# A change to a kernel

A Trainium2 kernel in raw Bass. Each change is traced through the code before it is run; then its result is given, and at the end why.

## The inputs

From the reference program:

~~~python
kernel_name = 'mk_flamingo_gated_d1_seqx_r4_0e168e'
~~~

The reference program's inputs, by name, type and shape:

~~~text
x: float32 [4, 1024, 256]
ctx_1024: float32 [4, 77, 256]
mask_BxS2_if1: int32 [4, 77]
g_xattn: float32 [1]
g_ffn: float32 [1]
L0_xattn_Wq: float32 [256, 256]
L0_xattn_Wk: float32 [256, 256]
L0_xattn_Wv: float32 [256, 256]
L0_xattn_Wo: float32 [256, 256]
L0_ffn_Wr: float32 [48, 256]
L0_ffn_W1: float32 [48, 4, 256, 256]
L0_ffn_b1: float32 [48, 4, 256]
L0_ffn_W2: float32 [48, 4, 256, 64]
L0_ffn_b2: float32 [48, 4, 64]
~~~

## The kernel

This version passes the check below. Parts that the changes do not touch are left out, as marked.

~~~python
from contextlib import ExitStack
import concourse.bass as bass
from concourse import mybir
F32 = mybir.dt.float32
BF16 = mybir.dt.bfloat16
I32 = mybir.dt.int32
U32 = mybir.dt.uint32
ALU = mybir.AluOpType
ACT = mybir.ActivationFunctionType
AX = mybir.AxisListType
one = bass.ds
P = 128
B, N, D = 4, 1024, 256
NK = 77
H, DK = 16, 16
DV = DK + 1
E, S, M, KO = 48, 4, 256, 64
KC = D // P
TOK = B * N
NT = TOK // P
CAP = int(1.5 * TOK / E)
EPS = 1e-5
HH = H // KC
FLAT = HH * NK
BANKS = ((0, 4), (4, 10), (10, 16))
CH = 124
NCH = -(-FLAT // CH)
HALF = N // 2
G2 = 64
LP = G2 + E
LT = 4
GT = LT // 2
NG = NT // LT
NL = 2 * NG
GB = NG // B
SORT = CAP.bit_length() - 1
ROUNDS = CAP // 8
RS = ROUNDS // LT
STEPS = NG * LT
W = 8
LOOPS = E // W
NM = S * 2
MASKED = -1e30
TAKEN = -3e38
GROUPS = ((0, 4), (4, 8), (8, 10))
PIECES = (((0, 4),), ((4, 8), (8, 10)), ((10, 16),))
FEW, MANY = 4, 6
TLAG, SLAG, DLAG, OLAG, GLAG = 1, 2, 3, 4, 5
FIRST_PAIR, LAST_PAIR = 4, NT // 2
PICK = GLAG + LT
META = 6
AHEAD = 3
V_BIAS = 3
V_CTX = V_BIAS + B + KC
V_KEYS = V_CTX + HH
V_VALUES = V_KEYS + 2 * B
V_BLOCKS = V_VALUES + KC * NCH
V_PARAMS = V_BLOCKS + 2
C_IDENT, C_SHIFTED, C_HEADS, C_ALL = 2, 4, 7, 14
C_MERGE = C_ALL + 16
A_GATE = 1
A_KEYS = A_GATE + HH
MERGE_LIM, MERGE_PLACE, MERGE_SUM = 21, 49, 52
def chunk(i):
    a = CH * i
    n = min(CH, FLAT - a)
    return a, n, a // NK, (a + n - 1) // NK - a // NK + 1
def there(k, lag):
    return not isinstance(k, int) or 0 <= k - lag < NT
def past(t, back):
    return not isinstance(t, int) or t >= back
def apart(eng, s, value):
    value = value if isinstance(value, int) else eng.to_reg(value)
    eng.wait_ge(s["ready"], 1)
    return value
def sort_stage(dve, a, b, n, w):
    av, bv = (t[:, 0:n * CAP].rearrange("p (m t w) -> p m t w", t=2, w=w) for t in (a, b))
    return (dve.tensor_tensor(bv[:, :, 0, :], av[:, :, 0, :], av[:, :, 1, :], ALU.max),
            dve.tensor_tensor(bv[:, :, 1, :], av[:, :, 0, :], av[:, :, 1, :], ALU.min))
def build(nc, x, ctx_in, mask, g_xattn, g_ffn, Wq, Wk, Wv, Wo, Wr, W1, b1, W2, b2, out):
    normed = nc.dram_tensor("normed", [TOK, D], F32, kind="Internal").ap()
    table = nc.dram_tensor("table", [E * NL * CAP, 2], F32, kind="Internal").ap()
    out_rows = out.rearrange("b n d -> (b n) d")
    with ExitStack() as ctx:
        def sb(name, shape, dt=F32):
            return ctx.enter_context(nc.sbuf_tensor(name, shape, dt))
        score_ps = ctx.enter_context(nc.psum_tensor("score_ps", [P, 4, 512], F32))
        bank = [ctx.enter_context(nc.psum_tensor(f"bank{i}", [P, 512], F32)) for i in range(4)]
# ... lines 89 to 93 left out
        s = {n: ctx.enter_context(nc.semaphore(n)) for n in names}
        x_in = [ctx.enter_context(nc.semaphore(f"x_in{i}")) for i in range(2 * B)]
        x2_stored = [ctx.enter_context(nc.semaphore(f"x2_stored{i}")) for i in range(2)]
        w_in = [ctx.enter_context(nc.semaphore(f"w_in{i}")) for i in range(W)]
        meta_in = [ctx.enter_context(nc.semaphore(f"meta_in{i}")) for i in range(W)]
        xg_in = [ctx.enter_context(nc.semaphore(f"xg_in{i}")) for i in range(4)]
        xall = sb("xall", [P, NT, D])
        wq, wk, wv, wo = (sb(n, [P, KC, D]) for n in ("wq", "wk", "wv", "wo"))
        kblk = sb("kblk", [P, B * KC, FLAT])
        vblk = sb("vblk", [CH, B, KC * NCH, 3 * DV])
        wrT = sb("wrT", [P, KC, E])
        b1T = sb("b1T", [P, E * S, 2])
        mask_col = sb("mask_col", [NK, B], I32)
        keep_col = sb("keep_col", [NK, B])
        bias_tab = sb("bias_tab", [P, 2 * B, NK], BF16)
        ident = sb("ident", [P, P])
        ident16 = sb("ident16", [P, P], BF16)
        head_of = sb("head_of", [P, HH])
        minus_half = sb("minus_half", [P, 1])
# ... lines 113 to 115 left out
        xn = sb("xn", [P, 2, D])
# ... lines 117 to 124 left out
        b1_sb = early_p[0:2 * E, B * H * DV:B * H * DV + 2 * M].rearrange("p (a m) -> p a m", a=2)
        wr_sb = early_p[0:E, B * H * DV + 2 * M:B * H * DV + 2 * M + D]
        shifted = early_p[0:NK, B * H * DV + 2 * M + D:B * H * DV + 2 * M + D + 2 * CH + NK]
        after = B * D + KC * B * NK
        row_bias, mask_f = (early_t[:, after + i * B * NK:after + (i + 1) * B * NK].rearrange("p (b k) -> p b k", b=B)
                            for i in range(2))
        mask_row = mask_f.bitcast(I32)
        top = sb("top", [P, 2, H])
        den = sb("den", [P, 2, H])
        o_sb = sb("o_sb", [P, 2, D])
        oT = sb("oT", [P, 2, KC, P])
        x2 = sb("x2", [P, 2, D])
        x2T = sb("x2T", [P, 2, KC, P])
        ln1 = [sb(f"ln1_{n}", [P, 2, w]) for n, w in (("st", 6), ("mv", 2), ("var", 1), ("rstd", 2))]
        ln2 = [sb(f"ln2_{n}", [P, 2, w]) for n, w in (("st", 6), ("mv", 2), ("var", 1), ("rstd", 2))]
        logit = sb("logit", [LP, GB * GT * P])
        work = sb("work", [LP, GT * P])
        m8 = sb("m8", [LP, 2, RS, 8])
        i8 = sb("i8", [LP, 2, RS, 8], U32)
        lval = sb("lval", [LP, NG, CAP])
# ... lines 145 to 174 left out
        def take(n):
            at[0] += n
            return free[:, at[0] - n:at[0]]
# ... lines 178 to 185 left out
        xt_ps, q_psum = bank[2][:, 0:D], bank[2][:, D:2 * D]
        ot_ps, y_psum = bank[3][:, 0:D], bank[3][:, D:2 * D]
        pv_psum, lg_psum = score_ps[:, 3, 0:H * DV], score_ps[:, 0, 512 - P:]
        h_psum = [score_ps[:, 2 * v:2 * v + 2, :].rearrange("p a (m t) -> p (a m) t", t=P) for v in range(2)]
        def block_ps(q):
            c, i = divmod(q, NCH)
            _, n, _, nh = chunk(i)
            starts = [0, 0]
            for m in range(i):
                starts[m // 3] += B * DV * chunk(m)[3]
            a = starts[i // 3]
            return score_ps[0:n, 2 * c + i // 3, a:a + B * DV * nh].rearrange("p (b w) -> p b w", b=B)
        block = ctx.enter_context(nc.Block())
        @block.sync
        def _(sp):
            def load_x(b, u):
                sp.dma_start(xpairs[:, 4 * b:4 * b + 4, u, :],
                             x[b, u * HALF:(u + 1) * HALF, :].rearrange("(j p) d -> p j d", p=P)
                             ).then_inc(x_in[2 * b + u], 16)
            def load_weights(e, i):
                sp.dma_start(w1[i][:], W1[one(e, 1)][0].rearrange("s (p c) m -> p s c m", c=KC)).then_inc(w_in[i], 16)
                sp.dma_start(w2[i][:], W2[one(e, 1)][0].rearrange("s (p c) k -> p s c k", c=2)).then_inc(w_in[i], 16)
                sp.dma_start(b2r[i][:], b2[one(e, 1)].rearrange("a s k -> a (s k)").broadcast_to([P, D])
                             ).then_inc(w_in[i], 16)
            def store_normed(b, j, u):
                sp.wait_ge(s["x2_ready"], 8 * b + 2 * j + u + 1)
                sp.dma_start(normed[one((8 * b + j + 4 * u) * P, P)], x2[:, u, :]).then_inc(x2_stored[u], 16)
            sp.dma_start(ctx_sb, ctx_in.rearrange("b k d -> k b d")).then_inc(s["ctx_in"], 16)
            load_x(0, 0)
# ... lines 215 to 220 left out
            with sp.Fori(0, B) as b:
# ... lines 222 to 224 left out
                for u in range(2):
                    sp.dma_start(out[one(b, 1)][0][u * HALF:(u + 1) * HALF].rearrange("(j p) d -> p j d", p=P),
                                 xpairs[:, one(4 * b, 4), u, :]).then_inc(s["out_stored"], 16)
            with sp.Fori(1, LOOPS) as it:
                for i in range(W):
# ... lines 230 to 234 left out
        def _(pool):
            made = [0]
            def make(ins):
                made[0] += 1
                ins.then_inc(s["consts"], 1)
                pool.wait_ge(s["consts"], made[0])
            def affine(t, compare, fill, base, pattern, channel):
                make(pool.affine_select(out=t, in_=t, compare_op=compare, fill=fill, base=base, pattern=pattern,
                                        channel_multiplier=channel))
# ... lines 244 to 254 left out
            make(pool.tensor_copy(ident16[:], ident[:]))
            pool.wait_ge(s["v_prep"], V_BIAS)
            for b in range(B):
                make(pool.affine_select(out=bias_tab[:, 2 * b, :], in_=row_bias[:, b, :], compare_op=ALU.is_ge,
# ... lines 259 to 267 left out
            make(pool.tensor_copy(base_f[0:E], base_i[0:E]))
            for t in (both, lim, wz, counts, cuts, run):
                make(pool.memset(t[:], 0.0))
            make(pool.tensor_copy(both[0:E], ident[0:E, 0:E]))
            make(pool.tensor_copy(both[G2:LP], ident[0:E, 0:E]))
            assert made[0] == C_MERGE
            def rstd(t, u, ln, ready, mid, done):
                _, mv, var, to = ln
                pool.wait_ge(s[ready], apart(pool, s, t + 1))
                pool.tensor_scalar(var[:, u, :], mv[:, u, 1:2], EPS, None, ALU.add).then_inc(s[mid], 1)
                pool.wait_ge(s[mid], 2 * t + 1)
                pool.tensor_tensor(to[:, u, 0:1], var[:, u, :], minus_half[:], ALU.pow).then_inc(s[mid], 1)
                pool.wait_ge(s[mid], apart(pool, s, 2 * t + 2))
                pool.tensor_scalar(to[:, u, 1:2], mv[:, u, 0:1], to[:, u, 0:1], -1.0, ALU.mult, ALU.mult
                                   ).then_inc(s[done], 1)
            def file(q, v):
                pool.wait_ge(s["places"], RS * q + RS)
                pool.tensor_copy(lval_by_step[:, one(q, 1), :], m8[:, v:v + 1].rearrange("p a r w -> p a (r w)")
                                 ).then_inc(s["filed"], 1)
                pool.tensor_copy(lidx_by_step[:, one(q, 1), :], i8[:, v:v + 1].rearrange("p a r w -> p a (r w)")
                                 ).then_inc(s["filed"], 1)
            def step(k, u):
                if there(k, 0):
                    rstd(k, u, ln1, "aggr1", "var1", "rstd1")
                if past(k, PICK + 1):
                    file(k - PICK - 1, (u + PICK + 1) % 2)
                if there(k, OLAG):
                    rstd(k - OLAG, (u + OLAG) % 2, ln2, "aggr2", "var2", "rstd2")
            for k in range(PICK + 1):
                step(k, k % 2)
            with pool.Fori((PICK + 1) // 2, LAST_PAIR) as n:
                for u in range(2):
                    step(2 * n + u, u)
            for k in range(NT, NT + GLAG):
                step(k, k % 2)
# ... lines 303 to 308 left out
            pool.tensor_tensor(ids_f, lidx[:], listbase[:].rearrange("p (l a) -> p l a", a=1)
                               .broadcast_to([LP, NG, CAP]), ALU.add).then_inc(s["ids_done"], 1)
            pool.wait_ge(s["ids_done"], 1)
            pool.tensor_copy(tab[:, :, :, 0].bitcast(U32), ids_f).then_inc(s["ids_done"], 1)
            def gather_meta(e, i):
                pool.tensor_copy(pick[:, i:i + 1], slot_of[:, one(e, 1)]).then_inc(s["picked"], 1)
                pool.wait_ge(s["picked"], apart(pool, s, e + 1))
                pool.indirect_dma_start(meta[:, i, :], None, table,
                                        bass.IndirectOffsetOnAxis(ap=pick[:, i:i + 1], axis=0)
                                        ).then_inc(meta_in[i], 16)
            def gather_tokens(e, uses, i):
                pool.wait_ge(meta_in[i], apart(pool, s, 16 * uses + 16))
                if past(e, 4):
                    pool.wait_ge(s["xg_ps"], apart(pool, s, e - 3))
                pool.indirect_dma_start(xg[i % 4], None, normed,
                                        bass.IndirectOffsetOnAxis(ap=meta[:, i, 0:1].bitcast(U32), axis=0)
                                        ).then_inc(xg_in[i % 4], 16)
            def scatter(e, i):
                pool.wait_ge(s["yo_ready"], apart(pool, s, e + 1))
                if past(e, 1):
                    pool.wait_ge(s["scattered"], apart(pool, s, 16 * e))
                pool.indirect_dma_start(out_rows, bass.IndirectOffsetOnAxis(ap=meta[:, i, 0:1].bitcast(U32), axis=0),
                                        yo[:, i % 2, :], None, compute_op=ALU.add).then_inc(s["scattered"], 16)
            def expert(it, i, last):
                e = W * it + i
                if not last or i + AHEAD < W:
                    gather_tokens(e + AHEAD, it + (i + AHEAD) // W, (i + AHEAD) % W)
                scatter(e, i)
                if not last or i + META < W:
                    gather_meta(e + META, (i + META) % W)
            pool.wait_ge(s["slots_ready"], 1)
            pool.wait_ge(s["table_stored"], 32)
            for u in range(2):
                pool.wait_ge(x2_stored[u], 16 * NT // 2)
            pool.wait_ge(s["out_stored"], 16 * 2 * B)
            for e in range(AHEAD):
# ... lines 345 to 358 left out
        def _(dve):
            prep = [0]
            def link(ins):
                prep[0] += 1
                ins.then_inc(s["v_prep"], 1)
                dve.wait_ge(s["v_prep"], prep[0])
            link(dve.memset(bank[1][:], 0.0))
            dve.wait_ge(s["small_in"], 16 * 6)
            link(dve.tensor_scalar(keep_col[:], mask_col[:], 0.0, None, ALU.not_equal))
            link(dve.tensor_scalar(row_bias, mask_row, 0.0, MASKED, ALU.is_equal, ALU.mult))
            for b in range(B):
                link(dve.tensor_copy(bias_tab[:, 2 * b + 1, :], row_bias[:, b, :]))
            dve.wait_ge(s["p_prep"], 1)
            for c in range(KC):
                link(dve.tensor_copy(ctxT[:, c, :], score_ps[:, c, 0:B * NK]))
            assert prep[0] == V_CTX
            dve.wait_ge(s["p_prep"], 2)
            dve.wait_ge(s["consts"], C_HEADS)
            keys = kblk[:].rearrange("p (b c) (h k) -> p b c h k", c=KC, h=HH)
            for h in range(HH):
                link(dve.tensor_scalar(keys[:, :, 0, h, :], score_ps[:, 2, 0:B * NK].rearrange("p (b k) -> p b k", b=B),
                                       head_of[:, h:h + 1], None, ALU.mult))
            dve.wait_ge(s["p_prep"], 3)
            for b in range(B):
                link(dve.tensor_scalar(vaug[:, b, :, 0:DK], bank[b][0:NK, 0:D].rearrange("p (h d) -> p h d", h=H),
                                       keep_col[:, b:b + 1], None, ALU.mult))
                link(dve.tensor_copy(vaug[:, b, :, DK:DV],
                                     keep_col[:, b:b + 1].broadcast_to([NK, H])))
            assert prep[0] == V_VALUES
            dve.wait_ge(s["p_prep"], 4)
            for q in range(KC * NCH):
                _, n, _, nh = chunk(q % NCH)
                link(dve.tensor_copy(vblk[0:n, :, q, 0:nh * DV], block_ps(q)))
            dve.wait_ge(s["p_prep"], 5)
            link(dve.tensor_copy(wrT[:], bank[2][:, 0:KC * E].rearrange("p (c e) -> p c e", c=KC)))
            link(dve.tensor_copy(b1T[:].rearrange("p n c -> p c n"),
                                 bank[3][:, 0:2 * E * S].rearrange("p (c n) -> p c n", c=2)))
            assert prep[0] == V_PARAMS
            dve.wait_ge(s["a_prep"], A_GATE)
            def load_logits(g):
                dve.wait_ge(s["lg_sb"], LT * g + LT)
                dve.wait_ge(s["taken"], ROUNDS * g + 1)
                dve.tensor_copy(work[:].rearrange("p (a c) -> p a c", a=1), logit_by_group[:, one(g % GB, 1), :]
                                ).then_inc(s["loaded"], 1)
            def most_of(q, v, rr, first=False):
                if first:
                    dve.wait_ge(s["loaded"], apart(dve, s, q // LT + 3))
                else:
                    dve.wait_ge(s["taken"], apart(dve, s, RS * q + rr + 1))
                if rr == 0:
                    dve.wait_ge(s["filed"], apart(dve, s, 2 * q + 2))
                dve.max(m8[:, v, rr, :], work[:]).then_inc(s["eight"], 1)
            def places_of(q, v, rr):
                dve.wait_ge(s["eight"], apart(dve, s, RS * q + rr + 1))
                dve.max_index(i8[:, v, rr, :], m8[:, v, rr, :], work[:]).then_inc(s["places"], 1)
            def take_out(q, v, rr):
                dve.wait_ge(s["places"], apart(dve, s, RS * q + rr + 1))
                dve.match_replace(work[:], m8[:, v, rr, :], work[:], TAKEN).then_inc(s["taken"], 1)
            def step(k, u):
# ... lines 418 to 438 left out
                                      top[:, v, FEW:].rearrange("p (q h a) -> p q h a", q=2, a=1)
                                      .broadcast_to([P, 2, MANY, NK]), ALU.subtract).then_inc(s["s_sub"], 1)
                    dve.tensor_tensor(p[:, 0:FEW, :], few, top[:, v, 0:FEW].rearrange("p (h a) -> p h a", a=1)
                                      .broadcast_to([P, FEW, NK]), ALU.subtract).then_inc(s["s_sub"], 1)
                if picking:
                    places_of(q, vq, 0)
                if there(k, 0):
                    if isinstance(k, int) and k < 2:
                        dve.wait_ge(x_in[k], 16)
                    dve.bn_stats(ln1[0][:, u % 2, :], xall[:, one(k, 1), :]).then_inc(s["stat1"], 1)
                if picking:
                    take_out(q, vq, 0)
                if there(k, 0):
                    dve.wait_ge(s["stat1"], apart(dve, s, k + 1))
                    dve.bn_aggr(ln1[1][:, u % 2, :], ln1[0][:, u % 2, :]).then_inc(s["aggr1"], 1)
                if picking:
                    most_of(q, vq, 1)
                    places_of(q, vq, 1)
                    take_out(q, vq, 1)
                    most_of(q, vq, 2)
                t, v = k - DLAG, (u + DLAG) % 2
                if there(k, DLAG):
                    pv = pv_psum.rearrange("p (h d) -> p h d", d=DV)
                    inverse = den[:, v, :].rearrange("p (h a) -> p h a", a=1)
                    dve.wait_ge(s["pv_ps"], t + 1)
                    dve.reciprocal(inverse, pv[:, :, DK:DV]).then_inc(s["den_done"], 1)
                if picking:
                    places_of(q, vq, 2)
                if there(k, DLAG):
# ... lines 468 to 470 left out
                    dve.tensor_tensor(o_sb[:, v, :].rearrange("p (h d) -> p h d", d=DK), pv[:, :, 0:DK],
                                      inverse.broadcast_to([P, H, DK]), ALU.mult).then_inc(s["o_ready"], 1)
                if picking:
                    take_out(q, vq, 2)
                    most_of(q, vq, 3)
                t, v = k - OLAG, (u + OLAG) % 2
                if there(k, OLAG):
                    dve.wait_ge(s["y_ps"], t + 1)
                    dve.scalar_tensor_tensor(out=xall[:, one(t, 1), :], in0=y_psum.rearrange("p (a d) -> p a d", a=1),
                                             scalar=gate[:, 0:1], in1=xall[:, one(t, 1), :], op0=ALU.mult,
                                             op1=ALU.add).then_inc(s["x1_ready"], 1)
                if picking:
                    places_of(q, vq, 3)
                if there(k, OLAG):
                    dve.wait_ge(s["x1_ready"], apart(dve, s, t + 1))
                    dve.bn_stats(ln2[0][:, v, :], xall[:, one(t, 1), :]).then_inc(s["stat2"], 1)
                if picking:
                    take_out(q, vq, 3)
                if there(k, OLAG):
                    dve.wait_ge(s["stat2"], apart(dve, s, t + 1))
                    dve.bn_aggr(ln2[1][:, v, :], ln2[0][:, v, :]).then_inc(s["aggr2"], 1)
            for k in range(3 * LT):
                if k == 2:
                    for i in range(2, 2 * B):
                        dve.wait_ge(x_in[i], 16)
                step(k, k % LT)
            with dve.Fori(3, NT // LT) as n:
                for u in range(LT):
                    step(LT * n + u, u)
            for k in range(NT, NT + GLAG):
                step(k, k % LT)
# ... lines 502 to 534 left out
            def then(ins, more=False):
                merged[0] += 1
                ins.then_inc(s["merge"], 1)
                if not more:
                    dve.wait_ge(s["merge"], merged[0])
            dve.wait_ge(s["premerge"], ordered[0])
            dve.wait_ge(s["filed"], 2 * STEPS + 4)
            dve.wait_ge(s["consts"], C_MERGE)
            then(dve.tensor_tensor(sort_a, ahead_b[:, 0:CAP], lval[:, NG - 1, ::-1], ALU.max))
            for stage in range(SORT):
# ... lines 545 to 559 left out
            def by_list(t, half):
                return t[:].rearrange("p k (b u h) -> p k b u h", b=B, u=2)[:, :, :, half, :]
            def of_half(t, half):
                return t[G2 * half:G2 * half + E].rearrange("p k (b h) -> p k b h", b=B)
# ... lines 564 to 566 left out
            def sums(a, b, to):
                w = 1
                while w < NL:
                    if 2 * w == NL:
                        dst = to
                    else:
                        dst = run[:, b, NG:]
                    then(dve.tensor_tensor(dst, run[:, a, NG:], run[:, a, NG - w:NG + NL - w], ALU.add))
                    a, b = b, a
                    w *= 2
# ... lines 577 to 601 left out
            dve.wait_ge(s["turn"], 1)
            dve.tensor_copy(slot_of[:], bank[0][:, 0:E]).then_inc(s["slots_ready"], 1)
            def turned(e, v):
                dve.wait_ge(s["xg_ps"], e + 1)
                dve.tensor_copy(xgT[:, v, :, :], bank[2][:, D * v:D * v + D].rearrange("p (c t) -> p c t", c=KC)
                                ).then_inc(s["xg_sb"], 1)
            def weigh(e, i):
                dve.wait_ge(s["y2_ps"], e + 1)
                dve.tensor_tensor(yb[:, i % 2, :], bank[3 - 2 * (i % 2)][:, 0:D], b2r[i][:], ALU.add
                                  ).then_inc(s["yb_done"], 1)
                dve.wait_ge(s["yb_done"], e + 1)
                if past(e, 2):
                    dve.wait_ge(s["scattered"], 16 * (e - 1))
                dve.tensor_scalar(yo[:, i % 2, :], yb[:, i % 2, :], meta[:, i, 1:2], None, ALU.mult
                                  ).then_inc(s["yo_ready"], 1)
            def expert(it, i, last):
                if not last or i + 1 < W:
                    turned(W * it + i + 1, (i + 1) % 2)
                weigh(W * it + i, i)
# ... lines 621 to 629 left out
        def _(act):
            for dst, src in ((mask_row, mask.rearrange("(a b) k -> a b k", a=1).broadcast_to([P, B, NK])),
# ... lines 632 to 635 left out
                             (b1_sb, b1.rearrange("e s m -> (e s) m").rearrange("(a p) m -> p a m", a=2))):
                act.dma_start(dst, src, allow_slow_non_contiguous=True).then_inc(s["small_in"], 16)
            act.preload_act_table(ACT.Exp)
            act.wait_ge(s["small_in"], 16 * 6)
            act.activation(gate[:], gate_in[:], ACT.Tanh).then_inc(s["a_prep"], 1)
            act.wait_ge(s["p_prep"], 2)
            act.wait_ge(s["consts"], C_HEADS)
            keys = kblk[:].rearrange("p (b c) (h k) -> p b c h k", c=KC, h=HH)
            for h in range(HH):
                act.activation(keys[:, :, 1, h, :], score_ps[:, 3, 0:B * NK].rearrange("p (b k) -> p b k", b=B),
                               ACT.Copy, scale=head_of[:, h:h + 1]).then_inc(s["a_prep"], 1)
            def normalise(t, u, ln, to, rstd, done):
                act.wait_ge(s[rstd], t + 1)
                act.activation(to[:, u:u + 1, :], xall[:, one(t, 1), :], ACT.Identity, bias=ln[3][:, u, 1:2],
                               scale=ln[3][:, u, 0:1]).then_inc(s[done], 1)
            def step(k, u):
                def turn_out(t, v, ready, src, dst, done, scale=1.0):
                    act.wait_ge(s[ready], t + 1)
                    act.activation(dst[:, v, :, :], src.rearrange("p (c t) -> p c t", c=KC), ACT.Copy, scale=scale
                                   ).then_inc(s[done], 1)
                def probs_out(g):
                    t, v = k - DLAG, (u + DLAG) % 2
                    q0, q1 = GROUPS[g]
                    act.wait_ge(s["pt_ps"], 3 * t + g + 1)
                    act.activation(probT[0:CH, v, q0:q1, :], bank[g % 2][0:CH, 0:P * (q1 - q0)]
                                   .rearrange("p (q t) -> p q t", t=P), ACT.Copy).then_inc(s["pt_sb"], 1)
                if there(k, TLAG):
                    turn_out(k - TLAG, (u + TLAG) % 2, "xT_ps", xt_ps, xT, "xT_sb")
                if there(k, GLAG):
                    t, v = k - GLAG, (u + GLAG) % 2
                    if past(t, 2):
                        act.wait_ge(s["x2T_ps"], t - 1)
                        act.wait_ge(x2_stored[v], 8 * (t - v))
                    normalise(t, v, ln2, x2, "rstd2", "x2_ready")
                if there(k, DLAG):
                    probs_out(0)
                    probs_out(1)
                if there(k, TLAG):
                    turn_out(k - TLAG, (u + TLAG) % 2, "q_ps", q_psum, qT, "q_sb", DK ** -0.5)
                if there(k, DLAG):
                    probs_out(2)
                if there(k, OLAG):
                    turn_out(k - OLAG, (u + OLAG) % 2, "oT_ps", ot_ps, oT, "oT_sb")
                if there(k, SLAG):
                    t, v = k - SLAG, (u + SLAG) % 2
                    act.wait_ge(s["s_sub"], 2 * t + 2)
                    act.activation(prob[:, v, :], prob[:, v, :], ACT.Exp).then_inc(s["p_exp"], 1)
                if there(k, 0):
                    if past(k, 2):
                        act.wait_ge(s["xT_ps"], k - 1)
                    normalise(k, u, ln1, xn, "rstd1", "xn_ready")
                if there(k, GLAG):
                    turn_out(k - GLAG, (u + GLAG) % 2, "x2T_ps", xt_ps, x2T, "x2T_sb")
                if there(k, GLAG):
                    t, v = k - GLAG, (u + GLAG) % 2
                    act.wait_ge(s["lg_ps"], t + 1)
                    if past(t, 8):
                        act.wait_ge(s["loaded"], t // LT + 1)
                    j = t // 2 % 4
                    act.activation(logit[G2 * v:G2 * v + E, one(j * P, P)], lg_psum[G2 * v:G2 * v + E, :], ACT.Copy
                                   ).then_inc(s["lg_sb"], 1)
# ... lines 697 to 703 left out
            act.wait_ge(s["merge"], MERGE_LIM)
            act.activation(expo, best, ACT.Exp, bias=lim[0:E, 1:2], accum_out=wz[0:E, 1:2]).then_inc(s["exp_done"], 1)
            act.activation(vexp, lval[:], ACT.Exp, bias=lim[:, 1:2]).then_inc(s["exp_done"], 1)
            act.wait_ge(s["exp_done"], 2)
            act.wait_ge(s["merge"], MERGE_SUM)
            act.activation(tab[:, :, :, 1], vexp, ACT.Copy, scale=wz[:, 0:1]).then_inc(s["exp_done"], 1)
            act.wait_ge(s["ids_done"], 2)
            act.wait_ge(s["exp_done"], 3)
# ... lines 712 to 716 left out
            def expert(it, i):
                e = W * it + i
                for m in range(NM):
                    act.wait_ge(s["h_ps"], 2 * e + m // 4 + 1)
                    if m == 0 and past(e, 2):
                        act.wait_ge(s["y2_ps"], e - 1)
                    act.activation(hT[:, i % 2, m, :], h_psum[i % 2][:, m, :], ACT.Gelu,
                                   bias=b1T[:].rearrange("p n c -> p (n c)")[:, one(NM * e + m, 1)]
                                   ).then_inc(s["h_act"], 1)
# ... lines 726 to 732 left out
        def _(pe):
            pe.wait_ge(s["ctx_in"], 16)
            pe.wait_ge(s["consts"], C_SHIFTED)
            for c in range(KC):
                for b in range(B):
                    mm = pe.transpose(score_ps[:, c, b * NK:(b + 1) * NK], ctx_sb[:, b, c * P:(c + 1) * P],
                                      ident[0:NK, 0:NK])
            mm.then_inc(s["p_prep"], 1)
            pe.wait_ge(s["v_prep"], V_CTX)
            pe.wait_ge(s["wts_in"], 64)
            for c in range(KC):
                for k in range(KC):
                    mm = pe.matmul(score_ps[:, 2 + c, 0:B * NK], wk[:, k, c * P:(c + 1) * P], ctxT[:, k, :],
                                   start=(k == 0), stop=(k == KC - 1))
            mm.then_inc(s["p_prep"], 1)
            for b in range(B):
                for k in range(KC):
                    mm = pe.matmul(bank[b][0:NK, 0:D], ctxT[:, k, b * NK:(b + 1) * NK], wv[:, k, :],
                                   start=(k == 0), stop=(k == KC - 1))
            mm.then_inc(s["p_prep"], 1)
            pe.wait_ge(s["v_prep"], V_VALUES)
            pe.wait_ge(s["a_prep"], A_KEYS)
            for q in range(KC * NCH):
                a, n, h0, nh = chunk(q % NCH)
                for h in range(nh):
                    at = CH - (NK * (h0 + h) - a)
                    mm = pe.matmul(block_ps(q)[:, :, h * DV:(h + 1) * DV], shifted[:, at:at + n],
                                   vaug[:, :, HH * (q // NCH) + h0 + h, :], start=True, stop=True)
            mm.then_inc(s["p_prep"], 1)
            pe.wait_ge(s["small_in"], 16 * 6)
            for c in range(KC):
                pe.transpose(bank[2][:, c * E:(c + 1) * E], wr_sb[:, c * P:(c + 1) * P], ident[0:E, 0:E])
            for c in range(2):
                for a in range(2):
                    mm = pe.transpose(bank[3][:, (2 * c + a) * 2 * E:(2 * c + a + 1) * 2 * E], b1_sb[:, a, c::2],
                                      ident[0:2 * E, 0:2 * E])
            mm.then_inc(s["p_prep"], 1)
            pe.wait_ge(s["v_prep"], V_PARAMS)
            pe.wait_ge(s["consts"], C_ALL)
            def turn(dst, src, v, done):
                for c in range(KC):
                    mm = pe.transpose(dst[:, c * P:(c + 1) * P], src[:, v, c * P:(c + 1) * P], ident[:])
                mm.then_inc(s[done], 1)
            def turn_probs(k, u, g):
                t, v = k - DLAG, (u + DLAG) % 2
# ... lines 778 to 784 left out
                for q in range(q0, q1):
                    a, n, _, _ = chunk(q % NCH)
                    a += FLAT * (q // NCH)
                    mm = pe.transpose(bank[g % 2][0:n, (q - q0) * P:(q - q0 + 1) * P], prob[:, v, a:a + n], ident[:])
                mm.then_inc(s["pt_ps"], 1)
            def step(k, u):
                if there(k, SLAG):
# ... lines 792 to 796 left out
                    for q in (1, 2, 0):
                        if q == 0 and there(k, GLAG + 1):
                            pe.wait_ge(s["lg_sb"], k - GLAG)
                        first, n = BANKS[q][0], (BANKS[q][1] - BANKS[q][0]) * NK
                        for i, (h0, h1) in enumerate(PIECES[q]):
# ... lines 802 to 805 left out
                        mm = pe.matmul(score_ps[:, q, 0:n], ident16[:],
                                       bias_tab[:, one(t // 8 * 2 + other, 1), :].broadcast_to([P, n // NK, NK]),
                                       start=False, stop=True, skip_group_check=True)
                    mm.then_inc(s["s_ps"], 1)
                if there(k, TLAG):
                    t, v = k - TLAG, (u + TLAG) % 2
                    pe.wait_ge(s["xn_ready"], t + 1)
                    if there(k, GLAG + 1):
                        pe.wait_ge(s["x2T_sb"], k - GLAG)
                    turn(xt_ps, xn, v, "xT_ps")
                if there(k, DLAG):
                    turn_probs(k, u, 0)
                    turn_probs(k, u, 1)
                if there(k, TLAG):
                    t, v = k - TLAG, (u + TLAG) % 2
                    pe.wait_ge(s["xT_sb"], t + 1)
                    for c in range(KC):
                        for i in range(KC):
                            mm = pe.matmul(q_psum[:, c * P:(c + 1) * P], wq[:, i, c * P:(c + 1) * P], xT[:, v, i, :],
                                           start=(i == 0), stop=(i == KC - 1))
                    mm.then_inc(s["q_ps"], 1)
                if there(k, DLAG):
                    turn_probs(k, u, 2)
# ... lines 829 to 834 left out
                if there(k, DLAG):
# ... lines 836 to 839 left out
                    for q in range(KC * NCH):
# ... lines 841 to 844 left out
                        mm = pe.matmul(pv_psum[:, h0 * DV:(h0 + nh) * DV], probT[0:n, v, q, :],
                                       vblk[0:n, one(t // 8, 1), q, 0:nh * DV],
                                       start=(q == 0), stop=(q == KC * NCH - 1), skip_group_check=True)
                    mm.then_inc(s["pv_ps"], 1)
                if there(k, GLAG):
                    t, v = k - GLAG, (u + GLAG) % 2
                    pe.wait_ge(s["x2_ready"], t + 1)
                    if there(k, TLAG):
                        pe.wait_ge(s["q_sb"], k)
                    turn(xt_ps, x2, v, "x2T_ps")
                if there(k, OLAG):
                    t, v = k - OLAG, (u + OLAG) % 2
                    pe.wait_ge(s["oT_sb"], t + 1)
                    for i in range(KC):
                        mm = pe.matmul(y_psum, oT[:, v, i, :], wo[:, i, :], start=(i == 0), stop=(i == KC - 1))
                    mm.then_inc(s["y_ps"], 1)
                if there(k, GLAG):
                    t, v = k - GLAG, (u + GLAG) % 2
                    pe.wait_ge(s["x2T_sb"], t + 1)
                    if past(t, 1):
                        pe.wait_ge(s["lg_sb"], t)
                    if there(k, SLAG):
                        pe.wait_ge(s["s_sub"], 2 * (k - SLAG) + 2)
                    for i in range(KC):
                        mm = pe.matmul(lg_psum[G2 * v:G2 * v + E, :], wrT[:, i, :], x2T[:, v, i, :],
                                       start=(i == 0), stop=(i == KC - 1))
                    mm.then_inc(s["lg_ps"], 1)
            for k in range(2 * FIRST_PAIR):
                step(k, k % 2)
            with pe.Fori(FIRST_PAIR, LAST_PAIR) as n:
                for u in range(2):
                    step(2 * n + u, u)
            for k in range(NT, NT + GLAG):
                step(k, k % 2)
            pe.wait_ge(s["merge"], MERGE_PLACE)
            pe.matmul(bank[0][:, 0:E], place, both[:], start=True, stop=True).then_inc(s["turn"], 1)
            def turn_tokens(e, uses, i):
                pe.wait_ge(xg_in[i % 4], 16 * uses + 16)
                if past(e, 2):
                    pe.wait_ge(s["xg_sb"], e - 1)
                for c in range(KC):
                    mm = pe.transpose(bank[2][:, D * (i % 2) + c * P:D * (i % 2) + (c + 1) * P], xg[i % 4][:, c::2],
                                      ident[:])
                mm.then_inc(s["xg_ps"], 1)
            def hidden(it, i, half):
                e, v = W * it + i, i % 2
# ... lines 891 to 895 left out
                for m in range(NM // 2 * half, NM // 2 * (half + 1)):
                    sl, c = divmod(m, 2)
                    for k in range(KC):
                        mm = pe.matmul(h_psum[v][:, m, :], w1[i][:, sl, k, c::2], xgT[:, v, k, :],
                                       start=(k == 0), stop=(k == KC - 1))
                mm.then_inc(s["h_ps"], 1)
            def output(e, i):
                v = i % 2
                if past(e, 2):
                    pe.wait_ge(s["yb_done"], e - 1)
                pe.wait_ge(s["h_act"], NM * e + NM)
                for m in range(NM):
                    sl, c = divmod(m, 2)
                    mm = pe.matmul(bank[3 - 2 * v][:, KO * sl:KO * (sl + 1)], hT[:, v, m, :],
                                   w2[i][:, sl, c, :], start=(c == 0), stop=(c == 1))
                mm.then_inc(s["y2_ps"], 1)
            def expert(it, i, last):
                e = W * it + i
                hidden(it, i, 0)
                if past(e, 1):
                    output(e - 1, (i - 1) % W)
                if not last or i + 1 < W:
                    turn_tokens(e + 1, 2 * it + (i + 1) // 4, i + 1)
                hidden(it, i, 1)
# ... lines 920 to 928 left out
_INS = ["x", "ctx_1024", "mask_BxS2_if1", "g_xattn", "g_ffn", "L0_xattn_Wq", "L0_xattn_Wk", "L0_xattn_Wv",
        "L0_xattn_Wo", "L0_ffn_Wr", "L0_ffn_W1", "L0_ffn_b1", "L0_ffn_W2", "L0_ffn_b2"]
def kernel(**inputs):
# ... lines 932 to 937 left out
    for name in _INS:
        a = _np.ascontiguousarray(inputs[name])
        arrays[f"in_{name}_dram"] = a
        args.append(nc.dram_tensor(f"in_{name}_dram", a.shape, _mybir.dt.from_np(a.dtype), kind="ExternalInput").ap())
    args.append(nc.dram_tensor("out_0_dram", (B, N, D), F32, kind="ExternalOutput").ap())
# ... lines 943 to 946 left out
~~~

## The check

Each version is built for the chip and then run in the instruction-level simulator with its race detector on. The run must end, and the outputs must be finite and agree with the reference within bounds. A version can fail by a data race, a semaphore race, a deadlock, NaN or inf, wrong values, a read of memory that it has not written, or a refusal by the build. The simulator fills memory that was never written with NaN and refuses most reads of bytes that still belong to an earlier tile.

## Change 1, to the kernel above

~~~diff
--- before.py
+++ after.py
@@ -47,13 +47,13 @@
 FEW, MANY = 4, 6
 TLAG, SLAG, DLAG, OLAG, GLAG = 1, 2, 3, 4, 5
 FIRST_PAIR, LAST_PAIR = 4, NT // 2
+SETS = NT // 8
 PICK = GLAG + LT
 META = 6
 AHEAD = 3
-V_BIAS = 3
-V_CTX = V_BIAS + B + KC
-V_KEYS = V_CTX + HH
-V_VALUES = V_KEYS + 2 * B
+V_CTX = 1 + KC
+V_BIAS = V_CTX + HH + 2
+V_VALUES = V_BIAS + B + 2 * B
 V_BLOCKS = V_VALUES + KC * NCH
 V_PARAMS = V_BLOCKS + 2
 C_IDENT, C_SHIFTED, C_HEADS, C_ALL = 2, 4, 7, 14
@@ -69,6 +69,8 @@
     return not isinstance(k, int) or 0 <= k - lag < NT
 def past(t, back):
     return not isinstance(t, int) or t >= back
+def stat_tiles(k):
+    return [k] + [8 + (SETS - 1) * k + i for i in range(SETS - 1)] if k < 8 else []
 def apart(eng, s, value):
     value = value if isinstance(value, int) else eng.to_reg(value)
     eng.wait_ge(s["ready"], 1)
@@ -135,7 +137,8 @@
         oT = sb("oT", [P, 2, KC, P])
         x2 = sb("x2", [P, 2, D])
         x2T = sb("x2T", [P, 2, KC, P])
-        ln1 = [sb(f"ln1_{n}", [P, 2, w]) for n, w in (("st", 6), ("mv", 2), ("var", 1), ("rstd", 2))]
+        ln1 = [sb(f"ln1_{n}", [P, *w]) for n, w in (("st", (SETS, 6)), ("mv", (NT, 2)), ("var", (NT, 1)),
+                                                    ("rstd", (NT, 2)))]
         ln2 = [sb(f"ln2_{n}", [P, 2, w]) for n, w in (("st", 6), ("mv", 2), ("var", 1), ("rstd", 2))]
         logit = sb("logit", [LP, GB * GT * P])
         work = sb("work", [LP, GT * P])
@@ -271,14 +274,14 @@
             make(pool.tensor_copy(both[0:E], ident[0:E, 0:E]))
             make(pool.tensor_copy(both[G2:LP], ident[0:E, 0:E]))
             assert made[0] == C_MERGE
-            def rstd(t, u, ln, ready, mid, done):
+            def rstd(n, i, ln, ready, mid, done):
                 _, mv, var, to = ln
-                pool.wait_ge(s[ready], apart(pool, s, t + 1))
-                pool.tensor_scalar(var[:, u, :], mv[:, u, 1:2], EPS, None, ALU.add).then_inc(s[mid], 1)
-                pool.wait_ge(s[mid], 2 * t + 1)
-                pool.tensor_tensor(to[:, u, 0:1], var[:, u, :], minus_half[:], ALU.pow).then_inc(s[mid], 1)
-                pool.wait_ge(s[mid], apart(pool, s, 2 * t + 2))
-                pool.tensor_scalar(to[:, u, 1:2], mv[:, u, 0:1], to[:, u, 0:1], -1.0, ALU.mult, ALU.mult
+                pool.wait_ge(s[ready], apart(pool, s, n + 1))
+                pool.tensor_scalar(var[:, i, :], mv[:, i, 1:2], EPS, None, ALU.add).then_inc(s[mid], 1)
+                pool.wait_ge(s[mid], 2 * n + 1)
+                pool.tensor_tensor(to[:, i, 0:1], var[:, i, :], minus_half[:], ALU.pow).then_inc(s[mid], 1)
+                pool.wait_ge(s[mid], apart(pool, s, 2 * n + 2))
+                pool.tensor_scalar(to[:, i, 1:2], mv[:, i, 0:1], to[:, i, 0:1], -1.0, ALU.mult, ALU.mult
                                    ).then_inc(s[done], 1)
             def file(q, v):
                 pool.wait_ge(s["places"], RS * q + RS)
@@ -287,12 +290,15 @@
                 pool.tensor_copy(lidx_by_step[:, one(q, 1), :], i8[:, v:v + 1].rearrange("p a r w -> p a (r w)")
                                  ).then_inc(s["filed"], 1)
             def step(k, u):
-                if there(k, 0):
-                    rstd(k, u, ln1, "aggr1", "var1", "rstd1")
+                tiles = stat_tiles(k) if isinstance(k, int) else []
+                for i, t in enumerate(tiles[0:1]):
+                    rstd(SETS * k + i, t, ln1, "aggr1", "var1", "rstd1")
                 if past(k, PICK + 1):
                     file(k - PICK - 1, (u + PICK + 1) % 2)
                 if there(k, OLAG):
                     rstd(k - OLAG, (u + OLAG) % 2, ln2, "aggr2", "var2", "rstd2")
+                for i, t in enumerate(tiles[1:], 1):
+                    rstd(SETS * k + i, t, ln1, "aggr1", "var1", "rstd1")
             for k in range(PICK + 1):
                 step(k, k % 2)
             with pool.Fori((PICK + 1) // 2, LAST_PAIR) as n:
@@ -363,11 +369,6 @@
                 ins.then_inc(s["v_prep"], 1)
                 dve.wait_ge(s["v_prep"], prep[0])
             link(dve.memset(bank[1][:], 0.0))
-            dve.wait_ge(s["small_in"], 16 * 6)
-            link(dve.tensor_scalar(keep_col[:], mask_col[:], 0.0, None, ALU.not_equal))
-            link(dve.tensor_scalar(row_bias, mask_row, 0.0, MASKED, ALU.is_equal, ALU.mult))
-            for b in range(B):
-                link(dve.tensor_copy(bias_tab[:, 2 * b + 1, :], row_bias[:, b, :]))
             dve.wait_ge(s["p_prep"], 1)
             for c in range(KC):
                 link(dve.tensor_copy(ctxT[:, c, :], score_ps[:, c, 0:B * NK]))
@@ -378,6 +379,12 @@
             for h in range(HH):
                 link(dve.tensor_scalar(keys[:, :, 0, h, :], score_ps[:, 2, 0:B * NK].rearrange("p (b k) -> p b k", b=B),
                                        head_of[:, h:h + 1], None, ALU.mult))
+            dve.wait_ge(s["small_in"], 16 * 6)
+            link(dve.tensor_scalar(keep_col[:], mask_col[:], 0.0, None, ALU.not_equal))
+            link(dve.tensor_scalar(row_bias, mask_row, 0.0, MASKED, ALU.is_equal, ALU.mult))
+            assert prep[0] == V_BIAS
+            for b in range(B):
+                link(dve.tensor_copy(bias_tab[:, 2 * b + 1, :], row_bias[:, b, :]))
             dve.wait_ge(s["p_prep"], 3)
             for b in range(B):
                 link(dve.tensor_scalar(vaug[:, b, :, 0:DK], bank[b][0:NK, 0:D].rearrange("p (h d) -> p h d", h=H),
@@ -385,16 +392,19 @@
                 link(dve.tensor_copy(vaug[:, b, :, DK:DV],
                                      keep_col[:, b:b + 1].broadcast_to([NK, H])))
             assert prep[0] == V_VALUES
-            dve.wait_ge(s["p_prep"], 4)
-            for q in range(KC * NCH):
-                _, n, _, nh = chunk(q % NCH)
-                link(dve.tensor_copy(vblk[0:n, :, q, 0:nh * DV], block_ps(q)))
-            dve.wait_ge(s["p_prep"], 5)
-            link(dve.tensor_copy(wrT[:], bank[2][:, 0:KC * E].rearrange("p (c e) -> p c e", c=KC)))
-            link(dve.tensor_copy(b1T[:].rearrange("p n c -> p c n"),
-                                 bank[3][:, 0:2 * E * S].rearrange("p (c n) -> p c n", c=2)))
-            assert prep[0] == V_PARAMS
-            dve.wait_ge(s["a_prep"], A_GATE)
+            def prepare_rest():
+                for c in range(KC):
+                    dve.wait_ge(s["p_prep"], 4 + c)
+                    for q in range(NCH * c, NCH * (c + 1)):
+                        _, n, _, nh = chunk(q % NCH)
+                        link(dve.tensor_copy(vblk[0:n, :, q, 0:nh * DV], block_ps(q)))
+                assert prep[0] == V_BLOCKS
+                dve.wait_ge(s["p_prep"], 6)
+                link(dve.tensor_copy(wrT[:], bank[0][:, 0:KC * E].rearrange("p (c e) -> p c e", c=KC)))
+                link(dve.tensor_copy(b1T[:].rearrange("p n c -> p c n"),
+                                     bank[1][:, 0:2 * E * S].rearrange("p (c n) -> p c n", c=2)))
+                assert prep[0] == V_PARAMS
+                dve.wait_ge(s["a_prep"], A_GATE)
             def load_logits(g):
                 dve.wait_ge(s["lg_sb"], LT * g + LT)
                 dve.wait_ge(s["taken"], ROUNDS * g + 1)
@@ -442,16 +452,8 @@
                                       .broadcast_to([P, FEW, NK]), ALU.subtract).then_inc(s["s_sub"], 1)
                 if picking:
                     places_of(q, vq, 0)
-                if there(k, 0):
-                    if isinstance(k, int) and k < 2:
-                        dve.wait_ge(x_in[k], 16)
-                    dve.bn_stats(ln1[0][:, u % 2, :], xall[:, one(k, 1), :]).then_inc(s["stat1"], 1)
                 if picking:
                     take_out(q, vq, 0)
-                if there(k, 0):
-                    dve.wait_ge(s["stat1"], apart(dve, s, k + 1))
-                    dve.bn_aggr(ln1[1][:, u % 2, :], ln1[0][:, u % 2, :]).then_inc(s["aggr1"], 1)
-                if picking:
                     most_of(q, vq, 1)
                     places_of(q, vq, 1)
                     take_out(q, vq, 1)
@@ -489,10 +491,20 @@
                 if there(k, OLAG):
                     dve.wait_ge(s["stat2"], apart(dve, s, t + 1))
                     dve.bn_aggr(ln2[1][:, v, :], ln2[0][:, v, :]).then_inc(s["aggr2"], 1)
+                if isinstance(k, int) and k < 8:
+                    if k in (0, 2):
+                        for i in (range(4), None, range(4, 2 * B))[k]:
+                            dve.wait_ge(x_in[i], 16)
+                    for i, t in enumerate(stat_tiles(k)):
+                        if k:
+                            dve.wait_ge(s["aggr1"], SETS * (k - 1) + i + 1)
+                        dve.bn_stats(ln1[0][:, i, :], xall[:, t, :]).then_inc(s["stat1"], 1)
+                    for i, t in enumerate(stat_tiles(k)):
+                        dve.wait_ge(s["stat1"], SETS * k + i + 1)
+                        dve.bn_aggr(ln1[1][:, t, :], ln1[0][:, i, :]).then_inc(s["aggr1"], 1)
             for k in range(3 * LT):
                 if k == 2:
-                    for i in range(2, 2 * B):
-                        dve.wait_ge(x_in[i], 16)
+                    prepare_rest()
                 step(k, k % LT)
             with dve.Fori(3, NT // LT) as n:
                 for u in range(LT):
@@ -644,10 +656,9 @@
             for h in range(HH):
                 act.activation(keys[:, :, 1, h, :], score_ps[:, 3, 0:B * NK].rearrange("p (b k) -> p b k", b=B),
                                ACT.Copy, scale=head_of[:, h:h + 1]).then_inc(s["a_prep"], 1)
-            def normalise(t, u, ln, to, rstd, done):
-                act.wait_ge(s[rstd], t + 1)
-                act.activation(to[:, u:u + 1, :], xall[:, one(t, 1), :], ACT.Identity, bias=ln[3][:, u, 1:2],
-                               scale=ln[3][:, u, 0:1]).then_inc(s[done], 1)
+            def normalise(t, u, ln, i, to, done):
+                act.activation(to[:, u:u + 1, :], xall[:, one(t, 1), :], ACT.Identity, bias=ln[3][:, i, 1:2],
+                               scale=ln[3][:, i, 0:1]).then_inc(s[done], 1)
             def step(k, u):
                 def turn_out(t, v, ready, src, dst, done, scale=1.0):
                     act.wait_ge(s[ready], t + 1)
@@ -661,12 +672,6 @@
                                    .rearrange("p (q t) -> p q t", t=P), ACT.Copy).then_inc(s["pt_sb"], 1)
                 if there(k, TLAG):
                     turn_out(k - TLAG, (u + TLAG) % 2, "xT_ps", xt_ps, xT, "xT_sb")
-                if there(k, GLAG):
-                    t, v = k - GLAG, (u + GLAG) % 2
-                    if past(t, 2):
-                        act.wait_ge(s["x2T_ps"], t - 1)
-                        act.wait_ge(x2_stored[v], 8 * (t - v))
-                    normalise(t, v, ln2, x2, "rstd2", "x2_ready")
                 if there(k, DLAG):
                     probs_out(0)
                     probs_out(1)
@@ -676,16 +681,24 @@
                     probs_out(2)
                 if there(k, OLAG):
                     turn_out(k - OLAG, (u + OLAG) % 2, "oT_ps", ot_ps, oT, "oT_sb")
+                if there(k, GLAG):
+                    t, v = k - GLAG, (u + GLAG) % 2
+                    if past(t, 2):
+                        act.wait_ge(s["x2T_ps"], t - 1)
+                        act.wait_ge(x2_stored[v], 8 * (t - v))
+                    act.wait_ge(s["rstd2"], t + 1)
+                    normalise(t, v, ln2, v, x2, "x2_ready")
                 if there(k, SLAG):
                     t, v = k - SLAG, (u + SLAG) % 2
                     act.wait_ge(s["s_sub"], 2 * t + 2)
                     act.activation(prob[:, v, :], prob[:, v, :], ACT.Exp).then_inc(s["p_exp"], 1)
+                if there(k, GLAG):
+                    turn_out(k - GLAG, (u + GLAG) % 2, "x2T_ps", xt_ps, x2T, "x2T_sb")
                 if there(k, 0):
                     if past(k, 2):
                         act.wait_ge(s["xT_ps"], k - 1)
-                    normalise(k, u, ln1, xn, "rstd1", "xn_ready")
-                if there(k, GLAG):
-                    turn_out(k - GLAG, (u + GLAG) % 2, "x2T_ps", xt_ps, x2T, "x2T_sb")
+                    act.wait_ge(s["rstd1"], SETS * min(k, 8 - 1) + 1 if isinstance(k, int) and k < 8 else NT)
+                    normalise(k, u, ln1, one(k, 1), xn, "xn_ready")
                 if there(k, GLAG):
                     t, v = k - GLAG, (u + GLAG) % 2
                     act.wait_ge(s["lg_ps"], t + 1)
@@ -758,17 +771,16 @@
                     at = CH - (NK * (h0 + h) - a)
                     mm = pe.matmul(block_ps(q)[:, :, h * DV:(h + 1) * DV], shifted[:, at:at + n],
                                    vaug[:, :, HH * (q // NCH) + h0 + h, :], start=True, stop=True)
-            mm.then_inc(s["p_prep"], 1)
+                if q % NCH == NCH - 1:
+                    mm.then_inc(s["p_prep"], 1)
             pe.wait_ge(s["small_in"], 16 * 6)
             for c in range(KC):
-                pe.transpose(bank[2][:, c * E:(c + 1) * E], wr_sb[:, c * P:(c + 1) * P], ident[0:E, 0:E])
+                pe.transpose(bank[0][:, c * E:(c + 1) * E], wr_sb[:, c * P:(c + 1) * P], ident[0:E, 0:E])
             for c in range(2):
                 for a in range(2):
-                    mm = pe.transpose(bank[3][:, (2 * c + a) * 2 * E:(2 * c + a + 1) * 2 * E], b1_sb[:, a, c::2],
+                    mm = pe.transpose(bank[1][:, (2 * c + a) * 2 * E:(2 * c + a + 1) * 2 * E], b1_sb[:, a, c::2],
                                       ident[0:2 * E, 0:2 * E])
             mm.then_inc(s["p_prep"], 1)
-            pe.wait_ge(s["v_prep"], V_PARAMS)
-            pe.wait_ge(s["consts"], C_ALL)
             def turn(dst, src, v, done):
                 for c in range(KC):
                     mm = pe.transpose(dst[:, c * P:(c + 1) * P], src[:, v, c * P:(c + 1) * P], ident[:])
@@ -870,6 +882,9 @@
                                        start=(i == 0), stop=(i == KC - 1))
                     mm.then_inc(s["lg_ps"], 1)
             for k in range(2 * FIRST_PAIR):
+                if k == SLAG:
+                    pe.wait_ge(s["v_prep"], V_PARAMS)
+                    pe.wait_ge(s["consts"], C_ALL)
                 step(k, k % 2)
             with pe.Fori(FIRST_PAIR, LAST_PAIR) as n:
                 for u in range(2):
~~~

### Trace

1. Hunks in order.
   - Constants: SETS = 32//8 = 4, V_CTX and V_BIAS renumbered, V_KEYS gone.
   - `stat_tiles`: tile indices per step.
   - `ln1`: st [P,4,6], mv/var/rstd with 32 slots.
   - Pool `rstd` takes count n and slot i. Pool `step`: first tile of a set early, three late (aggr1, var1, rstd1).
   - DVE prep: mask work moved after keys; blocks and params moved into `prepare_rest` (wrT from bank 0, b1T from bank 1, p_prep 4, 5, 6).
   - DVE `step`: stats moved to the end, only for k < 8, with x_in waits. `prepare_rest` runs at k == 2.
   - ACT: `normalise` without its wait; x2 normalise, x2T copy and xn normalise reordered.
   - PE: p_prep per c, parameter transposes into banks 0 and 1, V_PARAMS/C_ALL waits moved to k == SLAG.

2. v_prep counts. HH = 8, KC = 2, B = 4, FLAT = 616, NCH = 5. DVE links: memset 1, ctxT 2 and 3 (V_CTX = 3), keys 4 to 11, keep_col 12, row_bias 13 (V_BIAS = 3+8+2 = 13), bias_tab 14 to 17, vaug 18 to 25 (V_VALUES = 25), blocks 35, params 37. All asserts hold. PE's wait at V_CTX covers ctxT and the memset of bank 1 that precedes the V matmuls.

3. Does the new V_BIAS = 13 close a cycle with Pool? DVE must pass `C_HEADS` = 7 for keys before link 13, while Pool waits at 13 just after `ident16`. The four bias selects come after that wait. The makes on lines 244 to 254 are left out, but C_ALL = 14 less four selects fits ten makes before the wait, at or above 7. Pool reads `row_bias` only after link 13 wrote it. No cycle shows.

4. p_prep. PE increments: ctx 1, keys 2, V 3, then q%5 == 4 gives 4 (q=4) and 5 (q=9), params 6. DVE waits 4+c, then 6. Does DVE read a bank that PE writes? `block_ps` uses bank 2c + i//3: c=0 uses score banks 0 and 1, c=1 uses 2 and 3. After p_prep 4 and before its V_PARAMS wait, PE writes only 2 and 3, then bank[0]/bank[1], and bank[2] in step 1. Disjoint banks, so the collision the Trainium skill describes for a bank and quadrant does not arise.

5. Banks 0 and 1 for parameters. Their previous readers are the vaug multiplies, finished by V_VALUES, for which PE waited before the block matmuls. The next writers are the prob transposes at k = 3, after V_PARAMS at k = 2. The zero memset of bank 1 protected rows 120:124 of q=4 (n = 120), read by `bank[g % 2][0:CH, ...]`. The b1 transposes fill all 128 rows of columns 0:384 with finite values, and matmuls read only `probT[0:n]`. No NaN enters.

6. PE step 1 now runs before V_PARAMS. It writes bank 2 (xT, q), whose V readers ended by V_VALUES. It reads ident, covered by C_SHIFTED = 4, and wq, covered by wts_in 64. The scores at k = 2 overwrite score_ps after V_PARAMS covers the block reads. bias_tab is covered too: odd rows by v_prep, even ones by C_ALL.

7. Early overlays: vaug, b1_sb, wr_sb and shifted sit in `early_p`; ctxT, row_bias and the mask in another region. What these alias is left out. If it is prob/probT, prob's first writer is DVE in step 2, after p_prep 6 proves the PE reads done; probT's is ACT at step 3, behind C_ALL. Stats steps 0 and 1 on DVE write only ln1.

8. Tiles. k=0: [0,8,9,10]; k=1: [1,11,12,13]; k=2: [2,14,15,16]; k=7: [7,29,30,31]. All 32 appear once. Tile t belongs to batch t//8, half t%2. Sets 0 and 1 touch batches 0 and 1: x_in 0 to 3 waited at k=0. Tile 16 is batch 2: x_in 4 to 7 waited at k=2. Is any tile already overwritten by x1? That write is at step t+4: tile 8's at 12, tile 31's at 35. All stats end in step 7, and tile t < 8 is measured in step t, so tile t is always measured first.

9. Stats buffers. For k ≥ 1, slot i waits aggr1 ≥ 4(k-1)+i+1, the aggregation that read it. bn_aggr waits stat1 ≥ 4k+i+1. All increments come from DVE, whose queue the Trainium skill calls strict FIFO, so each value names one instruction. At k=7 the last value is 32.

10. Pool. n = 4k+i rises 0..31; var1 waits 2n+1 and 2n+2 match two increments per call. `tiles[1:]` enumerates from 1. Unrolled steps run 0 to 9, so all eight sets are covered; symbolic k yields an empty list. mv, var and rstd slots are per tile and never reused. In step 7 the late three follow rstd2 of tile 3, whose aggr2 DVE does in step 7 before its stats, so Pool does not stall a supplier.

11. ACT waits. Tile k < 8 is the first of set k: 4k+1. From k = 8, NT = 32. Could a symbolic step reach this before 8 and lock? ACT step 6 at 32 would need DVE step 7. The ACT loop's lines 697 to 703 are left out; PE uses FIRST_PAIR = 4, so k = 8, and seven lines fit the same form. Step 8 needs only Pool step 7 and DVE step 7, which need PE step 7 and ACT up to step 7. No cycle on that reading.

12. ACT reorder. PE's x2T transpose waits x2_ready, now issued after probs_out(2), q and oT. The oT transpose's place is within hidden lines 829 to 834, ahead of x2T, so oT_ps does not need x2. Exp needs s_sub from DVE step k, fed by PE's first matmuls of the step. The x2T copy needs x2T_ps, for which x2_ready and q_sb precede it in ACT's order. xn comes later, but PE wants xn_ready = k+1 only in step k+1. Bank 2: the next xT transpose waits x2T_sb, unaffected. The moved rstd2 wait still stands before its normalise.

13. xall reuse: ACT reads tile k for xn before PE's q, scores and y of that tile, and DVE writes x1 after y_ps. Removing the old stats drops no link in that chain. DVE's x_in waits reach ACT through aggr1 and rstd1. The gate wait A_GATE sits in `prepare_rest`, before step 4.

14. Operand form: `ln[3][:, one(k,1), 1:2]` as scale and bias is [P,1,1] where [P,1] stood. One value per partition remains, and a register-offset bias already exists with b1T, though two-dimensional. The Trainium skill allows per-partition pointer operands and does not say how many unit dims a builder takes. Growth is 184-22 = 162 words, 648 bytes; no total can be formed.

15. Weighing: no fault is found. The remaining risks are the three-dimensional scale operand and the hidden ACT loop start. The riskiest new access is ACT's read of rstd slots written up to 24 steps ahead, closed by `SETS * min(k, 8 - 1) + 1 ... else NT`. The bank 0/1 reuse is closed by V_VALUES before it and V_PARAMS at k == SLAG. The forecast is a pass.

Verdict before the run: it passes the check (chance of passing: 83 in 100).

### Result

The version passed the check.

## Why change 1 passed

A near version failed with a data race:

~~~text
RaceCondition: Single-core race (core 0)
READ(xall) without proper synchronization with prior op WRITE(xall) that updates x_in2 to 16, but this READ only waited on x_in2 >= 0. The prior op is SDMA packets on HWDGE queue of SP (qSPDynamicHW) engines 0,1,2,3,4,5,6,7,8,9,10,11,12,13,14,15 (#7 on engine 0).
Prior Instruction I-59 :  SP DMACopy out=[dt.float32@xall_set+2048:[[8192, 128], [512, 4], [1, 256]]] in=[dt.float32@in_x_dram_set+262144:[[256, 128], [32768, 4], [1, 256]]] queue=qSPDynamicHW mode=Copy oob_is_err=True cce_op=AluOpType.bypass single_packet=False ant_dge_precooked=True  update:S[x_in2]+=16
[cut]
~~~

From that version to this one (the hunks that bear on the fault; 7 others are left out):

~~~diff
--- before.py
+++ after.py
@@ -490,4 +493,7 @@
                     dve.bn_aggr(ln2[1][:, v, :], ln2[0][:, v, :]).then_inc(s["aggr2"], 1)
                 if isinstance(k, int) and k < 8:
+                    if k in (0, 2):
+                        for i in (range(4), None, range(4, 2 * B))[k]:
+                            dve.wait_ge(x_in[i], 16)
                     for i, t in enumerate(stat_tiles(k)):
                         if k:
~~~

The place most likely to break is the early read of `xall`. The passing kernel read tiles 0 and 1 behind `dve.wait_ge(x_in[k], 16)` and the rest after the loop `for i in range(2, 2 * B)` at k == 2. The change drops both and lets step 0 measure tiles 0, 8, 9 and 10.

The load named in the message writes at offset 2048 with step 512. With 256 elements a tile, those are tiles 8, 10, 12 and 14, signalled by x_in2. The near version ran the same `dve.bn_stats(ln1[0][:, i, :], xall[:, t, :])` without the `x_in` loop in that block. Its message says the read "only waited on x_in2 >= 0". The reader is not printed; it is likely the statistics of tile 8.

`for i in (range(4), None, range(4, 2 * B))[k]` closes this. At k = 0 it waits for x_in 0 to 3, which covers sets 0 and 1, up to tile 13. At k = 2 it waits for 4 to 7, before tile 16, the first of batch 2. Each wait is for 16, the full count at which the Trainium skill says a DMA's data has landed. ACT inherits the order through aggr1 and `rstd1`. The rule applied is the checker's, in the message: a read needs proper synchronization with the load that writes its bytes, here by the wait for that load's increment.

On a chip. No chip run of this version is shown, and a pass in the simulator leaves that open.

The trace in hindsight. The forecast was right. Step 8 decided it: it listed the tiles of sets 0, 1, 2 and 7 and matched them to x_in 0 to 3 at k = 0 and 4 to 7 at k = 2; step 13 carried that order to ACT. Step 15 ranked the `rstd` slots as the riskiest access, while the near run points to the `x_in` waits.

Steps 3, 7, 11 and 12 leaned on left-out lines: Pool's constants, the early overlays, the ACT loop start and the oT transposes. The pass settles, for the build and simulator, those doubts and step 14's three-dimensional scale and bias operand.

To carry over. When a change makes statistics read tiles ahead of their step, map each early tile to the semaphore of the load that writes it, and check that a wait for that load's full 16 stands before the first read.
